# A change to a kernel

A Trainium2 kernel in raw Bass. Each change is traced through the code before it is run; then its result is given, and at the end why.

## The inputs

From the reference program:

~~~python
kernel_name = 'mk_xattn_ffn_d1_seqx_r2_16bc8c'
~~~

The reference program's inputs, by name, type and shape:

~~~text
x: float32 [4, 1024, 1024]
ctx_2048: float32 [4, 1024, 1024]
L0_ffn_pweight: float32 [1024, 1024, 4]
L0_ffn_nweight: float32 [1024, 1024, 4]
L0_ffn_exps: float32 [4]
L0_ffn_bexps: float32 [4]
L0_ffn_mask_weight: float32 [4]
L0_ffn_scale: float32 [1]
L0_ffn_pbias: float32 [1024, 4]
L0_ffn_nbias: float32 [1024, 4]
L0_ffn_biasscale: float32 [1]
~~~

## The kernel

This version passes the check below. Parts that the changes do not touch are left out, as marked.

~~~python
import math
from contextlib import ExitStack
import concourse.bass as bass
from concourse import mybir
ALU = mybir.AluOpType
ACT = mybir.ActivationFunctionType
AX_X = mybir.AxisListType.X
F32 = mybir.dt.float32
F16 = mybir.dt.float16
BF16 = mybir.dt.bfloat16
P = 128
B, SEQ, DM = 4, 1024, 1024
NT = SEQ // P
H, D = 16, 64
KT_N = DM // P
NBITS = 4
EPS = 1e-5
SCALE = D ** -0.5
LAG = 5
GROUP = 4
P_SHIFT = 10 * math.log(2)
MASKED = -1e30
ROUND = 1.5 * 2 ** 23
HPJ = [4, 4, 2, 2, 1, 1, 1, 1]
JPG = [GROUP // h for h in HPJ]
JOBS = [H // h for h in HPJ]
JOB0 = [sum(JOBS[:i]) for i in range(NT + 1)]
HEAD_STRIDE = [128, 256, 512, 512, 1024, 1024, 1024, 1024]
def has_linear(b, i):
    return not (isinstance(b, int) and b == 0 and i < LAG)
def has_weights(b, i):
    return isinstance(b, int) and b == 0 and i < 4
def weight_tiles_after(i, g):
    k = 4 * i + g
    return ([(k - 3) // 2] if k % 2 and k >= 3 else []) + ([7] if k == 15 else [])
def looped(i):
    return max(3 * JPG[i], JOBS[i] - 2)
def uses_of(first):
    b = 0 if first else 1
    seq = [("S", 0, 0)]
    for i in range(NT):
        seq += [("S", i, 1), ("S", i, 2), ("QT", i)]
        seq += [("KT", i)] if i < NT - 1 else []
        seq += [("YT", i)] if has_linear(b, i) else []
        for g in range(3):
            seq += [("S", i, q + 1) for q in steps_of_group(i, g) if q + 1 < JOBS[i]]
            seq += [("WT", o) for o in weight_tiles_after(i, g)] if has_weights(b, i) else []
        seq += [("S", i, q + 1) for q in range(3 * JPG[i] + 2, JOBS[i]) if q + 1 < JOBS[i]]
        if i < NT - 1:
            seq += [("S", i + 1, 0)]
            seq += [("WT", o) for o in weight_tiles_after(i, 3)] if has_weights(b, i) else []
            seq += [("FFN", i)] if has_linear(b, i) else []
        else:
            seq += [("KT", i)] + ([("FFN", i)] if has_linear(b, i) else [])
    return {u: n for n, u in enumerate(seq)}
def steps_of_group(i, g):
    return range(JPG[i] * g + 2, JPG[i] * g + JPG[i] + 2)
USE_FIRST, USE_LATER = uses_of(True), uses_of(False)
USE_BASE = 3
USE_LATER_BASE = USE_BASE + len(USE_FIRST)
class Use:
    def __init__(self, const, run=0):
        self.const, self.run = const, run
        self.slot = const % 2
        self.filled = const + run + 1
        self.released = const - const % 2 + 2 + run
        self.free = const - const % 2 + run
        self.wait_free = not (isinstance(run, int) and const + run < 2)
def use(b, *key):
    if isinstance(b, int) and b == 0:
        return Use(USE_BASE + USE_FIRST[key])
    return Use(USE_LATER_BASE - len(USE_LATER) + USE_LATER[key], len(USE_LATER) * b)
class Job:
    def __init__(self, b, i, s, g=0):
        self.b, self.i, self.s, self.g = b, i, s, g
        static = isinstance(g, int)
        q = JPG[i] * g + s
        self.heads = HPJ[i]
        self.blocks = self.heads * (i + 1)
        self.chunks = (self.blocks + 3) // 4
        self.keys = (i + 1) * P
        self.head0 = GROUP * g + HPJ[i] * s
        self.number = b * JOB0[NT] + JOB0[i] + q
        self.par = (q if static else s) % 2
        self.number1 = b * (JOB0[NT] - JOBS[0]) + JOB0[i] - JOBS[0] + q
        if static:
            self.use = use(b, "S", i, q) if q < JOBS[i] else None
        else:
            base = use(b, "S", i, 3)
            self.use = Use(base.const + s - 3, base.run + JPG[i] * g)
    def chunk_number(self, c):
        return self.number1 if c else self.number
def first_job(b, i):
    if i < NT:
        return Job(b, i, 0)
    j = Job(b, 0, 0)
    j.number = b * JOB0[NT] + JOB0[NT]
    j.use = Use(USE_LATER_BASE) if isinstance(b, int) and b == 0 else Use(
        USE_LATER_BASE, len(USE_LATER) * b)
    return j
def group_loop(eng, b, i, body):
    if JPG[i] == 1 or has_weights(b, i):
        for g in range(3):
            body(g)
    else:
        alike = 3 if JPG[i] > 2 else 2
        with eng.Fori(0, alike) as g:
            body(g)
        for g in range(alike, 3):
            body(g)
def batches(eng, section):
    for i in range(NT):
        section(0, i)
    with eng.Fori(1, B) as b:
        for i in range(NT):
            section(b, i)
def build(nc, x, ctx_in, pweight, nweight, exps, bexps, mask_weight, scale, pbias, nbias, biasscale, out):
# ... lines 118 to 120 left out
    WCH = 256
    NWCH = DM // WCH
    pw_t = pweight.rearrange("(o p) (c k) n -> o c p (k n)", p=P, k=WCH)
    nw_t = nweight.rearrange("(o p) (c k) n -> o c p (k n)", p=P, k=WCH)
    with ExitStack() as stack:
        def sb(name, shape, dt):
            return stack.enter_context(nc.sbuf_tensor(name, shape, dt))
        def sem(name):
            return stack.enter_context(nc.semaphore(name))
        wt = sb("wt", [P, 2, KT_N, DM], F16)
        v16 = sb("v16", [P, NT, H, 2 * D], F16)
        kt16 = sb("kt16", [P, NT, H, P], F16)
# ... lines 133 to 172 left out
        slot = stack.enter_context(nc.psum_tensor("slot", [P, 2, 1024], F32))
        ptb = stack.enter_context(nc.psum_tensor("ptb", [P, 2, 512], F32))
        oacc = stack.enter_context(nc.psum_tensor("oacc", [P, 8 * 2 * D], F32))
# ... lines 176 to 205 left out
        def tile(b, i):
            return NT * b + i
        def dve_wait_apart(column, s, value):
            nc.vector.wait_ge(s, value)
            nc.vector.memset(gate[:, column:column + 1], 0.0)
        def pool_wait_apart(column, s, value):
            nc.gpsimd.wait_ge(s, value)
            nc.gpsimd.tensor_tensor(gate[:, column:column + 1], half_neg[:, :], half_neg[:, :], ALU.add)
        block = stack.enter_context(nc.Block())
        @block.sync
        def _(sp):
            def load_x(b, k, t):
                if not (isinstance(t, int) and t < NT):
                    sp.wait_ge(xb_ready, t - NT + 1)
                src = x_t[t] if isinstance(t, int) else x_t[bass.ds(t % (B * NT), 1)].rearrange("a p d -> (a p) d")
                sp.dma_start(ring[:, k % NT, :], src).then_inc(x_in[k % 4], 16)
            def load_c(b, k, t):
                if not (isinstance(t, int) and t == 0):
                    sp.wait_ge(c_lo, t)
                src = c_t[t] if isinstance(t, int) else c_t[bass.ds(t % (B * NT), 1)].rearrange("a p d -> (a p) d")
                sp.dma_start(cin[:, :], src).then_inc(c_in[k % 2], 16)
            def keep_v(t, i, pv):
                sp.wait_ge(c_lo, t + 1)
                if pv is not None:
                    sp.wait_ge(pv_done, pv)
                sp.dma_start(v16[:, i % NT], c16[:, i % 2]).then_inc(v_in[i % 2], 16)
            def swap(u, i):
                sp.wait_ge(slot_released[u.slot], u.released)
                sp.dma_start(qs[0:D, i % 2], qt[D:P, i % 2]).then_inc(qs_in[i % 2], 16)
                sp.dma_start(qs[D:P, i % 2], qt[0:D, i % 2]).then_inc(qs_in[i % 2], 16)
            def load_w(n):
                if n >= 4:
                    sp.wait_ge(w_step, NBITS * (n - 3))
                sp.dma_start(pairs[n % 4][0], pw_t[n // NWCH, n % NWCH]).then_inc(w_in[n % 4], 16)
                sp.dma_start(pairs[n % 4][1], nw_t[n // NWCH, n % NWCH]).then_inc(w_in[n % 4], 16)
# ... lines 241 to 252 left out
            load_c(0, 1, 1)
            swap(Use(1), 0)
            keep_v(0, 0, None)
            def section(b, i):
                t = tile(b, i)
                load_x(b, i + 3, t + 3)
                load_c(b, i + 2, t + 2)
                if isinstance(b, int) and b == 0 and i == 4:
                    sp.wait_ge(w_step, NBITS * 32)
                if i < NT - 1:
                    keep_v(t + 1, i + 1, None)
                swap(use(b, "QT", i), i + 1)
                if i == NT - 1:
                    keep_v(t + 1, i + 1, b * JOB0[NT] + JOB0[NT])
                if has_weights(b, i):
                    for n in range(8 * i + 4, min(8 * i + 12, 32)):
                        load_w(n)
                if has_linear(b, i):
                    store(use(b, "FFN", i), t - LAG, i - LAG)
            def store(u, t, k):
                sp.wait_ge(slot_released[u.slot], u.released)
                dst = out_t[t] if isinstance(t, int) else out_t[bass.ds(t, 1)].rearrange("a p d -> (a p) d")
                sp.dma_start(dst, xb[:, k % 2, :]).then_inc(out_done[k % 2], 16)
            batches(sp, section)
            for k in range(LAG):
# ... lines 278 to 282 left out
        def _(pe):
            def take(u):
                if u.wait_free:
                    pe.wait_ge(slot_released[u.slot], u.free)
            def scores(j):
                i = j.i
                take(j.use)
                for hh in range(j.heads):
                    h = j.head0 + hh
                    base = hh * HEAD_STRIDE[i]
                    for w in range((i + 4) // 4):
                        blocks = min(4, i + 1 - 4 * w)
                        dst = slot[:, j.use.slot, base + 512 * w:base + 512 * w + blocks * P]
                        keys = kt16[:, 4 * w:4 * w + blocks, h, :]
                        diagonal = 4 * w + blocks == i + 1
                        pe.matmul(dst, qt[:, i % 2, h, :], keys, start=True, stop=False, skip_group_check=True)
                        last = pe.matmul(dst, qs[:, i % 2, h, :], keys, start=False, stop=not diagonal,
                                         skip_group_check=True)
                        if diagonal:
                            dst = slot[:, j.use.slot, base + i * P:base + (i + 1) * P]
                            last = pe.matmul(dst, idb[:, :], maskb[:, :], start=False, stop=True,
                                             skip_group_check=True)
                last.then_inc(slot_filled, 1)
            def scores_of_new_tile(b, i, j):
                for name in ("QT", "KT"):
                    u = use(b, name, i)
                    if u.slot != j.use.slot:
                        pe.wait_ge(slot_released[u.slot], u.released)
                n = (i + 1) // 2 + 1 + 4 * b
                pe.wait_ge(qs_in[(i + 1) % 2], 32 * n)
                scores(j)
            def transpose_p(j):
                pe.wait_ge(slot_released[j.use.slot], j.use.released)
                for c in range(j.chunks):
                    n = j.chunk_number(c)
                    if not (isinstance(n, int) and n == 0):
                        pe.wait_ge(lo_ready[c], n)
                    for k in range(4 * c, min(4 * c + 4, j.blocks)):
                        last = pe.transpose(ptb[:, c, (k - 4 * c) * P:(k - 4 * c + 1) * P],
                                            p32[:, j.par, k * P:(k + 1) * P], id32[:, :])
                    last.then_inc(pt_filled[c], 1)
            def values(j, g):
                i = j.i
                first_of_group = (j.s % JPG[i] == 0) if isinstance(j.g, int) else j.s == 0
                gn = 4 * tile(j.b, i) + g
                if first_of_group and not (isinstance(gn, int) and gn < 2):
                    pe.wait_ge(osb_ready, gn - 1)
                for c in range(j.chunks):
                    pe.wait_ge(lo_ready[c], j.chunk_number(c) + 1)
                for hh in range(j.heads):
                    h = j.head0 + hh
                    k0 = (HPJ[i] * j.s + hh) % GROUP
                    at = (g % 2) * (GROUP * 2 * D) + k0 * 2 * D
                    for blk in range(i + 1):
                        k = hh * (i + 1) + blk
                        cols = slice(k * P, (k + 1) * P)
                        pe.matmul(oacc[:, bass.ds(at, 2 * D)], pt_hi[:, j.par, cols], v16[:, blk, h, :],
                                  start=blk == 0, stop=False, skip_group_check=True)
                        last = pe.matmul(oacc[:, bass.ds(at, D)], pt_lo[:, j.par, cols], v16[:, blk, h, 0:D],
                                         start=False, stop=blk == i, skip_group_check=True)
                last.then_inc(pv_done, 1)
            def turn(u, src):
                take(u)
                for k in range(16):
                    last = pe.transpose(slot16[:, u.slot, k, :], src(k), id16[:, :])
                last.then_inc(slot_filled, 1)
            def turn_q(u, t):
                pe.wait_ge(q_lo, t + 1)
                turn(u, lambda k: q16[:, k, :])
            def turn_k(u, t, i):
                pe.wait_ge(c_lo, t + 1)
                turn(u, lambda k: c16[:, i % 2, k, :])
            def turn_y(u, t):
                pe.wait_ge(y_lo, t + 1)
                turn(u, lambda k: y16[:, k // KT_N, k % KT_N, :])
            def linear(u, turned, yt):
                take(u)
                if turned.slot != u.slot:
                    pe.wait_ge(slot_released[turned.slot], turned.released)
                terms = ((0, 0), (1, 0), (0, 1))
                for half in range(2):
                    for n, (a, c) in enumerate(terms):
                        for k in range(KT_N):
                            last = pe.matmul(slot[:, u.slot, half * 512:half * 512 + 512], yt[:, a, k, :],
                                             wt[:, c, k, half * 512:half * 512 + 512],
                                             start=n == 0 and k == 0, stop=n == len(terms) - 1 and k == KT_N - 1)
                last.then_inc(slot_filled, 1)
            pe.wait_ge(pool_const, 10)
            pe.wait_ge(bias_step, 18)
            for j in range(8):
                last = pe.matmul(slot[:, 0, j * P:(j + 1) * P], ones32[:, :], bdiag[:, j, :], start=True, stop=True)
            last.then_inc(slot_filled, 1)
            turn_q(Use(1), 0)
            turn_k(Use(2), 0, 0)
            for u in (Use(1), Use(2)):
                pe.wait_ge(slot_released[u.slot], u.released)
            pe.wait_ge(qs_in[0], 32)
            scores(Job(0, 0, 0))
            def section(b, i):
                t = tile(b, i)
                def step(j, g):
                    in_loop = not isinstance(j.g, int)
                    q = None if in_loop else JPG[i] * j.g + j.s
                    if in_loop or q + 1 < JOBS[i]:
                        scores(Job(b, i, j.s + 1, j.g))
                    if in_loop or q >= 2:
                        values(Job(b, i, j.s - 2, j.g), g)
                    if in_loop or q < JOBS[i]:
                        transpose_p(j)
                def ffn():
                    if has_linear(b, i):
                        linear(use(b, "FFN", i), use(b, "YT", i), yt)
                def turn_weights(g):
                    for o in weight_tiles_after(i, g) if has_weights(b, i) else []:
                        pe.wait_ge(w_lo, o + 1)
                        turn(use(b, "WT", o), lambda k: y16[:, k // KT_N, k % KT_N, :])
                step(Job(b, i, 0), 0)
                step(Job(b, i, 1), 0)
                pe.wait_ge(v_in[i % 2], 16 * (i // 2 + 1 + 4 * b))
                turn_q(use(b, "QT", i), t + 1)
                if i < NT - 1:
                    turn_k(use(b, "KT", i), t + 1, i + 1)
                if has_linear(b, i):
                    turn_y(use(b, "YT", i), t - LAG)
                def body(g):
                    for s in range(2, JPG[i] + 2):
                        step(Job(b, i, s, g), g)
                    if isinstance(g, int):
                        turn_weights(g)
                group_loop(pe, b, i, body)
                for q in range(3 * JPG[i] + 2, JOBS[i]):
                    step(Job(b, i, q), 3)
                if i < NT - 1:
                    for q in range(looped(i), JOBS[i] - 1):
                        values(Job(b, i, q), 3)
                    scores_of_new_tile(b, i, first_job(b, i + 1))
                    turn_weights(3)
                    ffn()
                    values(Job(b, i, JOBS[i] - 1), 3)
                else:
                    turn_k(use(b, "KT", i), t + 1, i + 1)
                    for q in range(looped(i), JOBS[i]):
                        values(Job(b, i, q), 3)
                    ffn()
                    scores_of_new_tile(b, i, first_job(b, i + 1))
            batches(pe, section)
            turn_y(end_turned(0), B * NT - LAG)
            for k in range(LAG):
                if k < LAG - 1:
                    turn_y(end_turned(k + 1), B * NT - LAG + k + 1)
                linear(end_linear(k), end_turned(k), end_yt[k % 2])
        @block.scalar
        def _(act):
            def exponentials(j):
                act.wait_ge(mx_ready, j.number + 1)
                nc.scalar.activation(nb[:, j.par, 0:j.heads], mx[:, j.par, 0:j.heads], ACT.Copy, bias=P_SHIFT,
                                     scale=-SCALE).then_inc(nb_ready, 1)
                act.wait_ge(nb_ready, j.number + 1)
                for hh in range(j.heads):
                    base = hh * HEAD_STRIDE[j.i]
                    last = nc.scalar.activation(
                        p32[:, j.par, hh * j.keys:(hh + 1) * j.keys], slot[:, j.use.slot, base:base + j.keys],
                        ACT.Exp, bias=nb[:, j.par, hh:hh + 1], scale=SCALE,
                        accum_out=rowsum[:, j.i % 2, bass.ds(j.head0 + hh, 1)])
                last.then_inc(slot_released[j.use.slot], 2)
            def high_parts(j):
                if not (isinstance(j.number, int) and j.number < 2):
                    act.wait_ge(pv_done, j.number - 1)
                for c in range(j.chunks):
                    act.wait_ge(pt_filled[c], j.chunk_number(c) + 1)
                    n = (min(4 * c + 4, j.blocks) - 4 * c) * P
                    nc.scalar.copy(pt_hi[:, j.par, 512 * c:512 * c + n], ptb[:, c, 0:n]).then_inc(hi_ready[c], 1)
            def output(b, i, g, pv):
                gn = 4 * tile(b, i) + g
                if not (isinstance(gn, int) and gn == 0):
                    act.wait_ge(osb_added, gn)
                act.wait_ge(pv_done, pv)
                nc.scalar.copy(osb[:, :, :].rearrange("p k c -> p (k c)"),
                               oacc[:, bass.ds((g % 2) * GROUP * 2 * D, GROUP * 2 * D)]).then_inc(osb_ready, 1)
            def take_first_half(u, dst):
                act.wait_ge(slot_filled, u.filled)
                nc.scalar.copy(dst, slot16[:, u.slot, 0:8, :]).then_inc(slot_released[u.slot], 1)
            def q_split(t, i, turned):
                act.wait_ge(q_norm, t + 1)
                if turned is not None:
                    act.wait_ge(slot_filled, turned.filled)
                nc.scalar.copy(q16[:, :, 0:D], norm32[:, :].rearrange("p (h d) -> p h d", d=D)).then_inc(q_hi, 1)
            def c_split(t, i, turned, n_in):
                act.wait_ge(c_in[i % 2], 16 * n_in)
                if turned is not None:
                    act.wait_ge(slot_filled, turned.filled)
                    act.wait_ge(v_in[i % 2], 16 * (n_in - 1))
                nc.scalar.copy(c16[:, i % 2, :, 0:D], cin[:, :].rearrange("p (h d) -> p h d", d=D)
                               ).then_inc(c_hi, 1)
            def y_split(t, turned):
                act.wait_ge(y_norm, t + 1)
                if turned is not None:
                    act.wait_ge(slot_filled, turned.filled)
                nc.scalar.copy(y16[:, 0, :, :], norm32[:, :].rearrange("p (k c) -> p k c", c=P)).then_inc(y_hi, 1)
            act.wait_ge(small_in, 16 * 7)
            nc.scalar.activation(coef, small[:, 8:12], ACT.Tanh, scale=0.5).then_inc(coef_tanh, 1)
            c_split(0, 0, None, 1)
            q_split(0, 0, None)
            act.wait_ge(slot_filled, 1)
            nc.scalar.copy(bias_row[:, :].rearrange("p (q j) -> p j q", j=8)[:, 0:4, :],
                           slot[:, 0, 0:512].rearrange("p (j q) -> p j q", j=4)).then_inc(slot_released[0], 1)
            take_first_half(Use(1), qt[:, 0, 0:8, :])
            take_first_half(Use(2), kt16[:, 0, 0:8, :])
            c_split(1, 1, None, 1)
            q_split(1, 1, Use(1))
            exponentials(Job(0, 0, 0))
            def section(b, i):
                first = isinstance(b, int) and b == 0
                t = tile(b, i)
                jobs0 = b * JOB0[NT] + JOB0[i]
                def prepare():
                    if i > 0:
                        c_turned = use(b, "KT", i - 1)
                    elif first:
                        c_turned = Use(2)
                    else:
                        c_turned = Use(USE_LATER_BASE - len(USE_LATER) - 2, len(USE_LATER) * b)
                    c_split(t + 2, i + 2, c_turned, (i + 2) // 2 + 1 + 4 * b)
                    q_split(t + 2, i + 2, use(b, "QT", i))
                    if has_linear(b, i + 1):
                        y_split(t - LAG + 1, None if not has_linear(b, i) else use(b, "YT", i))
                def weights_high(o):
                    act.wait_ge(w_step, NBITS * NWCH * (o + 1))
                    if o > 0:
                        act.wait_ge(slot_filled, use(0, "WT", o - 1).filled)
                    nc.scalar.copy(y16[:, 0, :, :], w32.rearrange("p (k c) -> p k c", c=P)).then_inc(w_hi, 1)
                def weights(g):
                    k = 4 * i + g
                    for n in (2 * k, 2 * k + 1):
                        act.wait_ge(w_in[n % 4], 32 * (n // 4 + 1))
                        for half in pairs[n % 4]:
                            last = nc.scalar.activation(half, half, ACT.Tanh, scale=0.5)
                        last.then_inc(th_ready, 1)
                    if k % 2 == 0 and k >= 2:
                        weights_high((k - 2) // 2)
                    for o in weight_tiles_after(i, g):
                        if o == 7:
                            weights_high(7)
                        take_first_half(use(b, "WT", o), wt[:, 0, :, o * P:(o + 1) * P])
                def step(j):
                    in_loop = not isinstance(j.g, int)
                    q = None if in_loop else JPG[i] * j.g + j.s
                    if in_loop or q < JOBS[i]:
                        high_parts(j)
                    if in_loop or q + 1 < JOBS[i]:
                        exponentials(Job(b, i, j.s + 1, j.g))
                step(Job(b, i, 0))
                step(Job(b, i, 1))
                take_first_half(use(b, "QT", i), qt[:, (i + 1) % 2, 0:8, :])
                if i < NT - 1:
                    take_first_half(use(b, "KT", i), kt16[:, (i + 1) % NT, 0:8, :])
                if has_linear(b, i):
                    take_first_half(use(b, "YT", i), yt[:, 0, :, :])
                def body(g):
                    for s in range(2, JPG[i] + 2):
                        step(Job(b, i, s, g))
                    output(b, i, g, jobs0 + JPG[i] * (g + 1))
                    if has_weights(b, i):
                        weights(g)
                group_loop(act, b, i, body)
                for q in range(3 * JPG[i] + 2, JOBS[i]):
                    step(Job(b, i, q))
                if i < NT - 1:
                    exponentials(first_job(b, i + 1))
                    prepare()
                    if has_weights(b, i):
                        weights(3)
                    output(b, i, 3, jobs0 + JOBS[i])
                else:
                    take_first_half(use(b, "KT", i), kt16[:, (i + 1) % NT, 0:8, :])
                    output(b, i, 3, jobs0 + JOBS[i])
                    prepare()
                    exponentials(first_job(b, i + 1))
            batches(act, section)
            for k in range(LAG):
                take_first_half(end_turned(k), end_yt[k % 2][:, 0, :, :])
                if k < LAG - 1:
                    y_split(B * NT - LAG + k + 1, end_turned(k))
        @block.vector
        def _(dve):
            def maxima(j):
                dve.wait_ge(slot_filled, j.use.filled)
                if not (isinstance(j.number, int) and j.number < 2):
                    dve.wait_ge(nb_ready, j.number - 1)
                src = slot[:, j.use.slot, :].rearrange("p (h c) -> p h c", c=HEAD_STRIDE[j.i])
                nc.vector.tensor_reduce(mx[:, j.par, 0:j.heads], src[:, 0:j.heads, 0:j.keys], AX_X, ALU.max
                                        ).then_inc(mx_ready, 1)
            def low_parts(j):
                for c in range(j.chunks):
                    dve.wait_ge(hi_ready[c], j.chunk_number(c) + 1)
                    n = (min(4 * c + 4, j.blocks) - 4 * c) * P
                    cols = slice(512 * c, 512 * c + n)
                    nc.vector.tensor_tensor(pt_lo[:, j.par, cols], ptb[:, c, 0:n], pt_hi[:, j.par, cols],
                                            ALU.subtract).then_inc(lo_ready[c], 1)
            def reciprocals(b, i, g, pv):
                gn = 4 * tile(b, i) + g
                if not (isinstance(gn, int) and gn == 0):
                    dve.wait_ge(att_ready, gn)
                dve.wait_ge(pv_done, pv)
                nc.vector.reciprocal(rinv[:, :], rowsum[:, i % 2, bass.ds(GROUP * g, GROUP)]).then_inc(rinv_ready, 1)
            def take_second_half(u, dst):
                dve.wait_ge(slot_filled, u.filled)
                nc.vector.tensor_copy(dst, slot16[:, u.slot, 8:16, :]).then_inc(slot_released[u.slot], 1)
            def moments(k, t, src, s_stats, s_mv, s_rs):
                if not (isinstance(t, int) and t == 0):
                    dve.wait_ge(s_rs, 3 * t)
                for half in range(2):
                    nc.vector.bn_stats(stats[:, k, 6 * half:6 * half + 6], src[:, 512 * half:512 * half + 512]
                                       ).then_inc(s_stats, 1)
                dve_wait_apart(k, s_stats, 2 * t + 2)
                nc.vector.bn_aggr(mv[:, k, :], stats[:, k, :]).then_inc(s_mv, 1)
            def q_moments(t, i, n_in):
                dve.wait_ge(x_in[i % 4], 16 * n_in)
                moments(0, t, ring[:, i % NT, :], q_stats, q_mv, q_rs)
            def q_split(t):
                dve.wait_ge(q_hi, t + 1)
                nc.vector.tensor_tensor(q16[:, :, D:2 * D], norm32[:, :].rearrange("p (h d) -> p h d", d=D),
                                        q16[:, :, 0:D], ALU.subtract).then_inc(q_lo, 1)
            def c_split(t, i):
                dve.wait_ge(c_hi, t + 1)
                nc.vector.tensor_tensor(c16[:, i % 2, :, D:2 * D], cin[:, :].rearrange("p (h d) -> p h d", d=D),
                                        c16[:, i % 2, :, 0:D], ALU.subtract).then_inc(c_lo, 1)
            def y_moments(t, i):
                dve.wait_ge(x1_ready, 4 * t + 4)
                moments(1, t, ring[:, i % NT, :], y_stats, y_mv, y_rs)
            def y_split(t):
                dve.wait_ge(y_hi, t + 1)
                nc.vector.tensor_tensor(y16[:, 1, :, :], norm32[:, :].rearrange("p (k c) -> p k c", c=P),
                                        y16[:, 0, :, :], ALU.subtract).then_inc(y_lo, 1)
            def result(u, t, i):
                dve.wait_ge(slot_filled, u.filled)
                dve.wait_ge(xb_ready, t + 1)
                nc.vector.tensor_tensor(xb[:, i % 2, :], slot[:, u.slot, :], xb[:, i % 2, :], ALU.add
                                        ).then_inc(slot_released[u.slot], 2)
            steps = [0]
            def bias_link(ins):
                steps[0] += 1
                ins.then_inc(bias_step, 1)
                dve.wait_ge(bias_step, steps[0])
            dve.wait_ge(coef_tanh, 1)
            bias_link(nc.vector.tensor_scalar(coef, coef, 0.5, 0.5, ALU.mult, ALU.add))
# ... lines 629 to 631 left out
            bit = bits[:, 0, :].rearrange("p (j n) -> p j n", n=NBITS)
            bias_link(nc.vector.tensor_scalar(bvec[:, :], bit[:, :, 0], small[:, 4:5], None, ALU.mult))
            for n in range(1, NBITS):
                bias_link(nc.vector.scalar_tensor_tensor(bvec[:, :], bit[:, :, n], small[:, 4 + n:5 + n], bvec[:, :],
                                                         ALU.mult, ALU.add))
            levels = float(2 ** NBITS - 1)
            bias_link(nc.vector.tensor_scalar(bvec[:, :], bvec[:, :], 1.0, -1.0, ALU.min, ALU.max))
            bias_link(nc.vector.tensor_scalar(bvec[:, :], bvec[:, :], levels, ROUND, ALU.mult, ALU.add))
            bias_link(nc.vector.tensor_scalar(bvec[:, :], bvec[:, :], ROUND, 1.0 / levels, ALU.subtract, ALU.mult))
            bias_link(nc.vector.tensor_scalar(bvec[:, :], bvec[:, :], small[:, 13:14], None, ALU.mult))
            assert steps[0] == 12
            dve.wait_ge(pool_const, 10)
            for j in range(8):
                ins = nc.vector.tensor_scalar(bdiag[:, j, :], id32[:, :], bvec[:, j:j + 1], None, ALU.mult)
                if j >= 2:
                    ins.then_inc(bias_step, 1)
# ... lines 648 to 651 left out
            q_moments(0, 0, 1)
            c_split(0, 0)
            q_split(0)
            take_second_half(Use(1), qt[:, 0, 8:16, :])
            take_second_half(Use(2), kt16[:, 0, 8:16, :])
            q_moments(1, 1, 1)
            c_split(1, 1)
            q_split(1)
            maxima(Job(0, 0, 0))
            def section(b, i):
                t = tile(b, i)
                jobs0 = b * JOB0[NT] + JOB0[i]
                def prepare():
                    q_moments(t + 2, i + 2, (i + 2) // 4 + 1 + 2 * b)
                    if has_linear(b, i + 1):
                        y_moments(t - LAG + 1, i - LAG + 1)
                    c_split(t + 2, i + 2)
                    q_split(t + 2)
                    if has_linear(b, i + 1):
                        y_split(t - LAG + 1)
                def weights_sum(n):
# ... lines 673 to 675 left out
                    dve.wait_ge(d_ready, n + 1)
                    if c == 0 and n > 0:
                        dve.wait_ge(w_lo, n // NWCH)
                    nc.vector.tensor_scalar(dst, diff[:, :, 0], coef[:, 0:1], None, ALU.mult).then_inc(w_step, 1)
                    for k in range(1, NBITS):
                        dve.wait_ge(w_step, NBITS * n + k)
                        nc.vector.scalar_tensor_tensor(dst, diff[:, :, k], coef[:, k:k + 1], dst,
                                                       ALU.mult, ALU.add).then_inc(w_step, 1)
                def weights_low(o):
                    dve.wait_ge(w_hi, o + 1)
                    nc.vector.tensor_tensor(y16[:, 1, :, :], w32.rearrange("p (k c) -> p k c", c=P),
                                            y16[:, 0, :, :], ALU.subtract).then_inc(w_lo, 1)
                def weights(g):
                    k = 4 * i + g
                    if k % 2 and k >= 3:
                        weights_low((k - 3) // 2)
                    for n in (2 * k - 2, 2 * k - 1) if k else ():
                        weights_sum(n)
                    for o in weight_tiles_after(i, g):
                        if o == 7:
                            weights_sum(30)
                            weights_sum(31)
                            weights_low(7)
                        take_second_half(use(b, "WT", o), wt[:, 1, :, o * P:(o + 1) * P])
                def step(j):
                    in_loop = not isinstance(j.g, int)
                    q = None if in_loop else JPG[i] * j.g + j.s
                    if in_loop or q + 1 < JOBS[i]:
                        maxima(Job(b, i, j.s + 1, j.g))
                    if in_loop or q < JOBS[i]:
                        low_parts(j)
                def ffn():
                    if has_linear(b, i):
                        result(use(b, "FFN", i), t - LAG, i - LAG)
                step(Job(b, i, 0))
                step(Job(b, i, 1))
                take_second_half(use(b, "QT", i), qt[:, (i + 1) % 2, 8:16, :])
                if i < NT - 1:
                    take_second_half(use(b, "KT", i), kt16[:, (i + 1) % NT, 8:16, :])
                if has_linear(b, i):
                    take_second_half(use(b, "YT", i), yt[:, 1, :, :])
                def body(g):
                    for s in range(2, JPG[i] + 2):
                        step(Job(b, i, s, g))
                    reciprocals(b, i, g, jobs0 + JPG[i] * (g + 1))
                    if has_weights(b, i):
                        weights(g)
                group_loop(dve, b, i, body)
                for q in range(3 * JPG[i] + 2, JOBS[i]):
                    step(Job(b, i, q))
                if i < NT - 1:
                    maxima(first_job(b, i + 1))
                    prepare()
                    if has_weights(b, i):
                        weights(3)
                    ffn()
                    reciprocals(b, i, 3, jobs0 + JOBS[i])
                else:
                    take_second_half(use(b, "KT", i), kt16[:, (i + 1) % NT, 8:16, :])
                    reciprocals(b, i, 3, jobs0 + JOBS[i])
                    prepare()
                    ffn()
                    maxima(first_job(b, i + 1))
            batches(dve, section)
            for k in range(LAG):
                t = B * NT - LAG + k
                if k < LAG - 1:
                    y_moments(t + 1, t + 1)
                take_second_half(end_turned(k), end_yt[k % 2][:, 1, :, :])
                if k < LAG - 1:
                    y_split(t + 1)
                if k > 0:
# ... lines 748 to 750 left out
        def _(pool):
            def deviation(k, t, s_mv, s_rs):
                pool_wait_apart(2 + 3 * k, s_mv, t + 1)
                nc.gpsimd.tensor_scalar(rstd[:, k, 0:1], mv[:, k, 1:2], EPS, None, ALU.add).then_inc(s_rs, 1)
                pool.wait_ge(s_rs, 3 * t + 1)
                nc.gpsimd.tensor_tensor(rstd[:, k, 1:2], rstd[:, k, 0:1], half_neg[:, :], ALU.pow).then_inc(s_rs, 1)
                pool_wait_apart(3 + 3 * k, s_rs, 3 * t + 2)
                nc.gpsimd.tensor_scalar(rstd[:, k, 2:3], mv[:, k, 0:1], rstd[:, k, 1:2], -1.0, ALU.mult, ALU.mult
                                        ).then_inc(s_rs, 1)
            def normalise(k, t, src, last_reader, done):
                if last_reader is not None:
                    pool.wait_ge(*last_reader)
                pool_wait_apart(4 + 3 * k, (q_rs, y_rs)[k], 3 * t + 3)
                nc.gpsimd.tensor_scalar(norm32[:, :], src, rstd[:, k, 1:2], rstd[:, k, 2:3], ALU.mult, ALU.add
                                        ).then_inc(done, 1)
            def add_attention(b, i, g):
                gn = 4 * tile(b, i) + g
                pool.wait_ge(osb_ready, gn + 1)
                if not (isinstance(gn, int) and gn == 0):
                    pool.wait_ge(x1_ready, gn)
                nc.gpsimd.tensor_tensor(att[:, :, :], osb[:, :, 0:D], osb[:, :, D:2 * D], ALU.add).then_inc(osb_added, 1)
                pool.wait_ge(osb_added, gn + 1)
                pool.wait_ge(rinv_ready, gn + 1)
                nc.gpsimd.tensor_tensor(att[:, :, :], att[:, :, :], rinv[:, :].unsqueeze(2).to_broadcast([P, GROUP, D]),
                                        ALU.mult).then_inc(att_ready, 1)
                pool.wait_ge(att_ready, gn + 1)
                dst = ring[:, i % NT, bass.ds(GROUP * D * g, GROUP * D)]
                nc.gpsimd.tensor_tensor(dst, dst, att[:, :, :].rearrange("p h d -> p (h d)"), ALU.add
                                        ).then_inc(x1_ready, 1)
            def add_bias(t, i, n_out):
                if n_out is not None:
                    pool.wait_ge(out_done[i % 2], 16 * n_out)
                nc.gpsimd.tensor_tensor(xb[:, i % 2, :], ring[:, i % NT, :], bias_row[:, :], ALU.add
                                        ).then_inc(xb_ready, 1)
# ... lines 785 to 791 left out
            for m in (id32, id16, idb):
                nc.gpsimd.affine_select(out=m[:, :], in_=m[:, :], compare_op=ALU.not_equal, fill=1.0, base=0,
                                        pattern=[[-1, P]], channel_multiplier=1).then_inc(pool_const, 1)
            nc.gpsimd.affine_select(out=maskb[:, :], in_=maskb[:, :], compare_op=ALU.is_ge, fill=MASKED, base=0,
                                    pattern=[[-1, P]], channel_multiplier=1).then_inc(pool_const, 1)
            deviation(0, 0, q_mv, q_rs)
# ... lines 798 to 800 left out
            def section(b, i):
                t = tile(b, i)
                def prepare():
                    deviation(0, t + 2, q_mv, q_rs)
                    normalise(0, t + 2, ring[:, (i + 2) % NT, :],
                              (y_lo, t - LAG + 1) if has_linear(b, i) else (q_lo, t + 2), q_norm)
                    if has_linear(b, i + 1):
                        u = t - LAG + 1
                        deviation(1, u, y_mv, y_rs)
                        normalise(1, u, ring[:, (i - LAG + 1) % NT, :], (q_lo, t + 3), y_norm)
                        add_bias(u, i - LAG + 1,
                                 4 * b + (i - LAG + 1) // 2 if has_linear(b, i - 1) else None)
                def weights(g):
                    for n in (8 * i + 2 * g, 8 * i + 2 * g + 1):
                        pool.wait_ge(th_ready, n + 1)
                        nc.gpsimd.tensor_tensor(pairs[n % 4][0], pairs[n % 4][0], pairs[n % 4][1], ALU.subtract
                                                ).then_inc(d_ready, 1)
                def body(g):
                    add_attention(b, i, g)
                    if has_weights(b, i):
                        weights(g)
                group_loop(pool, b, i, body)
                if i < NT - 1:
                    prepare()
                    if has_weights(b, i):
                        weights(3)
                    add_attention(b, i, 3)
                else:
                    add_attention(b, i, 3)
                    prepare()
            batches(pool, section)
            for k in range(LAG - 1):
                t = B * NT - LAG + k + 1
                deviation(1, t, y_mv, y_rs)
                normalise(1, t, ring[:, t % NT, :], (y_lo, t), y_norm)
                add_bias(t, t, t // 2)
END_USE = USE_LATER_BASE + (B - 1) * len(USE_LATER) + 1
def end_turned(k):
    return Use(END_USE + max(2 * k - 1, 0))
def end_linear(k):
    return Use(END_USE + min(2 * k + 2, 2 * LAG - 1))
_INS = ['x', 'ctx_2048', 'L0_ffn_pweight', 'L0_ffn_nweight', 'L0_ffn_exps', 'L0_ffn_bexps', 'L0_ffn_mask_weight',
        'L0_ffn_scale', 'L0_ffn_pbias', 'L0_ffn_nbias', 'L0_ffn_biasscale']
def kernel(**inputs):
    import numpy as _np
    import concourse.bacc as _bacc
# ... lines 847 to 849 left out
    for name in _INS:
        a = _np.ascontiguousarray(inputs[name])
        arrays[f"in_{name}_dram"] = a
        args.append(nc.dram_tensor(f"in_{name}_dram", a.shape, mybir.dt.from_np(a.dtype), kind="ExternalInput").ap())
    args.append(nc.dram_tensor("out_0_dram", (B, SEQ, DM), F32, kind="ExternalOutput").ap())
    build(nc, *args)
    r = _run(nc, [arrays], core_ids=[0])
    return r.results[0]["out_0_dram"]
~~~

## The check

Each version is built for the chip and then run in the instruction-level simulator with its race detector on. The run must end, and the outputs must be finite and agree with the reference within bounds. A version can fail by a data race, a semaphore race, a deadlock, NaN or inf, wrong values, a read of memory that it has not written, or a refusal by the build. The simulator fills memory that was never written with NaN and refuses most reads of bytes that still belong to an earlier tile.

## Change 1, to the kernel above

~~~diff
--- before.py
+++ after.py
@@ -37,26 +37,31 @@
     return max(3 * JPG[i], JOBS[i] - 2)
 def uses_of(first):
     b = 0 if first else 1
-    seq = [("S", 0, 0)]
+    seq = []
+    def scores_ahead(i, steps):
+        return [("S", *ahead(i, q)) for q in steps if ahead(i, q)]
     for i in range(NT):
-        seq += [("S", i, 1), ("S", i, 2), ("QT", i)]
+        seq += scores_ahead(i, range(2)) + [("QT", i)]
         seq += [("KT", i)] if i < NT - 1 else []
         seq += [("YT", i)] if has_linear(b, i) else []
         for g in range(3):
-            seq += [("S", i, q + 1) for q in steps_of_group(i, g) if q + 1 < JOBS[i]]
+            seq += scores_ahead(i, steps_of_group(i, g))
             seq += [("WT", o) for o in weight_tiles_after(i, g)] if has_weights(b, i) else []
-        seq += [("S", i, q + 1) for q in range(3 * JPG[i] + 2, JOBS[i]) if q + 1 < JOBS[i]]
+        seq += scores_ahead(i, range(3 * JPG[i] + 2, JOBS[i]))
         if i < NT - 1:
-            seq += [("S", i + 1, 0)]
             seq += [("WT", o) for o in weight_tiles_after(i, 3)] if has_weights(b, i) else []
             seq += [("FFN", i)] if has_linear(b, i) else []
         else:
-            seq += [("KT", i)] + ([("FFN", i)] if has_linear(b, i) else [])
+            seq += [("KT", i), ("S", NT, 0), ("S", NT, 1)] + ([("FFN", i)] if has_linear(b, i) else [])
     return {u: n for n, u in enumerate(seq)}
 def steps_of_group(i, g):
     return range(JPG[i] * g + 2, JPG[i] * g + JPG[i] + 2)
+def ahead(i, q):
+    if q + 2 < JOBS[i]:
+        return i, q + 2
+    return (i + 1, q + 2 - JOBS[i]) if q < JOBS[i] and i < NT - 1 else None
 USE_FIRST, USE_LATER = uses_of(True), uses_of(False)
-USE_BASE = 3
+USE_BASE = 5
 USE_LATER_BASE = USE_BASE + len(USE_FIRST)
 class Use:
     def __init__(self, const, run=0):
@@ -67,9 +72,13 @@
         self.free = const - const % 2 + run
         self.wait_free = not (isinstance(run, int) and const + run < 2)
 def use(b, *key):
+    if key[:2] == ("S", 0) and key[2] < 2:
+        return Use(USE_BASE - 2 + key[2]) if isinstance(b, int) and b == 0 else use_before(b, "S", NT, key[2])
     if isinstance(b, int) and b == 0:
         return Use(USE_BASE + USE_FIRST[key])
     return Use(USE_LATER_BASE - len(USE_LATER) + USE_LATER[key], len(USE_LATER) * b)
+def use_before(b, *key):
+    return Use(USE_LATER_BASE - 2 * len(USE_LATER) + USE_LATER[key], len(USE_LATER) * b)
 class Job:
     def __init__(self, b, i, s, g=0):
         self.b, self.i, self.s, self.g = b, i, s, g
@@ -86,18 +95,24 @@
         if static:
             self.use = use(b, "S", i, q) if q < JOBS[i] else None
         else:
-            base = use(b, "S", i, 3)
-            self.use = Use(base.const + s - 3, base.run + JPG[i] * g)
+            base = use(b, "S", i, 4)
+            self.use = Use(base.const + s - 4, base.run + JPG[i] * g)
     def chunk_number(self, c):
         return self.number1 if c else self.number
-def first_job(b, i):
-    if i < NT:
-        return Job(b, i, 0)
-    j = Job(b, 0, 0)
-    j.number = b * JOB0[NT] + JOB0[NT]
-    j.use = Use(USE_LATER_BASE) if isinstance(b, int) and b == 0 else Use(
-        USE_LATER_BASE, len(USE_LATER) * b)
+def next_job(b, i, q):
+    if i < NT - 1:
+        return Job(b, i + 1, q)
+    j = Job(b, 0, q)
+    j.number = b * JOB0[NT] + JOB0[NT] + q
+    j.use = use(b, "S", NT, q)
     return j
+def job_ahead(b, i, s, g=0):
+    if not isinstance(g, int):
+        return Job(b, i, s + 2, g)
+    q = JPG[i] * g + s
+    if ahead(i, q) is None:
+        return None
+    return Job(b, i, s + 2, g) if q + 2 < JOBS[i] else next_job(b, i, q + 2 - JOBS[i])
 def group_loop(eng, b, i, body):
     if JPG[i] == 1 or has_weights(b, i):
         for g in range(3):
@@ -378,13 +393,17 @@
                 pe.wait_ge(slot_released[u.slot], u.released)
             pe.wait_ge(qs_in[0], 32)
             scores(Job(0, 0, 0))
+            scores(Job(0, 0, 1))
             def section(b, i):
                 t = tile(b, i)
                 def step(j, g):
                     in_loop = not isinstance(j.g, int)
                     q = None if in_loop else JPG[i] * j.g + j.s
-                    if in_loop or q + 1 < JOBS[i]:
-                        scores(Job(b, i, j.s + 1, j.g))
+                    coming = job_ahead(b, i, j.s, j.g)
+                    if coming and not in_loop and q + 2 == JOBS[i]:
+                        scores_of_new_tile(b, i, coming)
+                    elif coming:
+                        scores(coming)
                     if in_loop or q >= 2:
                         values(Job(b, i, j.s - 2, j.g), g)
                     if in_loop or q < JOBS[i]:
@@ -393,7 +412,7 @@
                     if has_linear(b, i):
                         linear(use(b, "FFN", i), use(b, "YT", i), yt)
                 def turn_weights(g):
-                    for o in weight_tiles_after(i, g) if has_weights(b, i) else []:
+                    for o in weight_tiles_after(i, g) if has_weights(b, i) else ():
                         pe.wait_ge(w_lo, o + 1)
                         turn(use(b, "WT", o), lambda k: y16[:, k // KT_N, k % KT_N, :])
                 step(Job(b, i, 0), 0)
@@ -410,21 +429,19 @@
                     if isinstance(g, int):
                         turn_weights(g)
                 group_loop(pe, b, i, body)
+                if i == NT - 1:
+                    turn_k(use(b, "KT", i), t + 1, i + 1)
                 for q in range(3 * JPG[i] + 2, JOBS[i]):
                     step(Job(b, i, q), 3)
-                if i < NT - 1:
-                    for q in range(looped(i), JOBS[i] - 1):
-                        values(Job(b, i, q), 3)
-                    scores_of_new_tile(b, i, first_job(b, i + 1))
-                    turn_weights(3)
-                    ffn()
-                    values(Job(b, i, JOBS[i] - 1), 3)
-                else:
-                    turn_k(use(b, "KT", i), t + 1, i + 1)
-                    for q in range(looped(i), JOBS[i]):
-                        values(Job(b, i, q), 3)
-                    ffn()
-                    scores_of_new_tile(b, i, first_job(b, i + 1))
+                if i == NT - 1:
+                    scores_of_new_tile(b, i, next_job(b, i, 0))
+                for q in range(looped(i), JOBS[i] - 1):
+                    values(Job(b, i, q), 3)
+                if i == NT - 1:
+                    scores(next_job(b, i, 1))
+                turn_weights(3)
+                ffn()
+                values(Job(b, i, JOBS[i] - 1), 3)
             batches(pe, section)
             turn_y(end_turned(0), B * NT - LAG)
             for k in range(LAG):
@@ -491,6 +508,7 @@
             c_split(1, 1, None, 1)
             q_split(1, 1, Use(1))
             exponentials(Job(0, 0, 0))
+            exponentials(Job(0, 0, 1))
             def section(b, i):
                 first = isinstance(b, int) and b == 0
                 t = tile(b, i)
@@ -498,10 +516,8 @@
                 def prepare():
                     if i > 0:
                         c_turned = use(b, "KT", i - 1)
-                    elif first:
-                        c_turned = Use(2)
                     else:
-                        c_turned = Use(USE_LATER_BASE - len(USE_LATER) - 2, len(USE_LATER) * b)
+                        c_turned = Use(2) if first else use_before(b, "KT", NT - 1)
                     c_split(t + 2, i + 2, c_turned, (i + 2) // 2 + 1 + 4 * b)
                     q_split(t + 2, i + 2, use(b, "QT", i))
                     if has_linear(b, i + 1):
@@ -529,8 +545,8 @@
                     q = None if in_loop else JPG[i] * j.g + j.s
                     if in_loop or q < JOBS[i]:
                         high_parts(j)
-                    if in_loop or q + 1 < JOBS[i]:
-                        exponentials(Job(b, i, j.s + 1, j.g))
+                    if job_ahead(b, i, j.s, j.g):
+                        exponentials(job_ahead(b, i, j.s, j.g))
                 step(Job(b, i, 0))
                 step(Job(b, i, 1))
                 take_first_half(use(b, "QT", i), qt[:, (i + 1) % 2, 0:8, :])
@@ -545,19 +561,17 @@
                     if has_weights(b, i):
                         weights(g)
                 group_loop(act, b, i, body)
+                if i == NT - 1:
+                    take_first_half(use(b, "KT", i), kt16[:, (i + 1) % NT, 0:8, :])
                 for q in range(3 * JPG[i] + 2, JOBS[i]):
                     step(Job(b, i, q))
-                if i < NT - 1:
-                    exponentials(first_job(b, i + 1))
-                    prepare()
-                    if has_weights(b, i):
-                        weights(3)
-                    output(b, i, 3, jobs0 + JOBS[i])
-                else:
-                    take_first_half(use(b, "KT", i), kt16[:, (i + 1) % NT, 0:8, :])
-                    output(b, i, 3, jobs0 + JOBS[i])
-                    prepare()
-                    exponentials(first_job(b, i + 1))
+                if i == NT - 1:
+                    exponentials(next_job(b, i, 0))
+                    exponentials(next_job(b, i, 1))
+                prepare()
+                if has_weights(b, i):
+                    weights(3)
+                output(b, i, 3, jobs0 + JOBS[i])
             batches(act, section)
             for k in range(LAG):
                 take_first_half(end_turned(k), end_yt[k % 2][:, 0, :, :])
@@ -658,6 +672,7 @@
             c_split(1, 1)
             q_split(1)
             maxima(Job(0, 0, 0))
+            maxima(Job(0, 0, 1))
             def section(b, i):
                 t = tile(b, i)
                 jobs0 = b * JOB0[NT] + JOB0[i]
@@ -700,8 +715,8 @@
                 def step(j):
                     in_loop = not isinstance(j.g, int)
                     q = None if in_loop else JPG[i] * j.g + j.s
-                    if in_loop or q + 1 < JOBS[i]:
-                        maxima(Job(b, i, j.s + 1, j.g))
+                    if job_ahead(b, i, j.s, j.g):
+                        maxima(job_ahead(b, i, j.s, j.g))
                     if in_loop or q < JOBS[i]:
                         low_parts(j)
                 def ffn():
@@ -721,21 +736,18 @@
                     if has_weights(b, i):
                         weights(g)
                 group_loop(dve, b, i, body)
+                if i == NT - 1:
+                    take_second_half(use(b, "KT", i), kt16[:, (i + 1) % NT, 8:16, :])
                 for q in range(3 * JPG[i] + 2, JOBS[i]):
                     step(Job(b, i, q))
-                if i < NT - 1:
-                    maxima(first_job(b, i + 1))
-                    prepare()
-                    if has_weights(b, i):
-                        weights(3)
-                    ffn()
-                    reciprocals(b, i, 3, jobs0 + JOBS[i])
-                else:
-                    take_second_half(use(b, "KT", i), kt16[:, (i + 1) % NT, 8:16, :])
-                    reciprocals(b, i, 3, jobs0 + JOBS[i])
-                    prepare()
-                    ffn()
-                    maxima(first_job(b, i + 1))
+                if i == NT - 1:
+                    maxima(next_job(b, i, 0))
+                    maxima(next_job(b, i, 1))
+                prepare()
+                if has_weights(b, i):
+                    weights(3)
+                ffn()
+                reciprocals(b, i, 3, jobs0 + JOBS[i])
             batches(dve, section)
             for k in range(LAG):
                 t = B * NT - LAG + k
@@ -820,21 +832,17 @@
                     if has_weights(b, i):
                         weights(g)
                 group_loop(pool, b, i, body)
-                if i < NT - 1:
-                    prepare()
-                    if has_weights(b, i):
-                        weights(3)
-                    add_attention(b, i, 3)
-                else:
-                    add_attention(b, i, 3)
-                    prepare()
+                prepare()
+                if has_weights(b, i):
+                    weights(3)
+                add_attention(b, i, 3)
             batches(pool, section)
             for k in range(LAG - 1):
                 t = B * NT - LAG + k + 1
                 deviation(1, t, y_mv, y_rs)
                 normalise(1, t, ring[:, t % NT, :], (y_lo, t), y_norm)
                 add_bias(t, t, t // 2)
-END_USE = USE_LATER_BASE + (B - 1) * len(USE_LATER) + 1
+END_USE = USE_LATER_BASE + (B - 1) * len(USE_LATER)
 def end_turned(k):
     return Use(END_USE + max(2 * k - 1, 0))
 def end_linear(k):
~~~

### Trace

1. Hunks in order.
- `uses_of`, `ahead`, `USE_BASE = 5`: scores run two jobs ahead; the order of `slot` uses changes.
- `use`, `use_before`: the keys for the first two jobs of tile 0.
- `Job`, `next_job`, `job_ahead`: the looped base is now S4; touches the `slot_filled` and `slot_released` values.
- PE: `step` issues job q+2, through `scores_of_new_tile` when q+2 == JOBS; the tail is reordered; touches `slot`, `qt`, `qs`, `kt16`, `qs_in`.
- ACT: two exponentials ahead (`p32`, `nb`, `rowsum`); the tail is unified.
- DVE: two maxima ahead (`mx`); tail unified.
- Pool: at i = 7 `prepare` now precedes `add_attention(b, i, 3)`.
- `END_USE` loses its +1.

2. Use counts. JOBS = 4,4,8,8,16,16,16,16, sum 88. USE_LATER: 88 S (86 plus S NT 0 and 1), 8 QT, 8 KT, 8 YT, 8 FFN = 120, which is even, so slot parity holds over b. USE_FIRST: 88+16+3+3+8 WT = 118, so USE_LATER_BASE = 123. The start uses are 0 bias, 1 turn_q, 2 turn_k, 3 and 4 scores. The last use at b=3 is 123-120+119+360 = 482, and END_USE = 123+360 = 483. Consistent.

3. `use_before` at b=1: 123-240+k+120 = 3+k. The tail KT7, S NT0, S NT1, FFN7 gives 119 to 122. In USE_FIRST the same tail sits at 5+114 = 119 onward. The two agree.

4. Does the looped base break for s=2,3 at g=0? With order S2,S3,QT,KT,YT,S4, `base.const + s - 4` names KT and YT, not S2 and S3. `transpose_p(j)` then waits for the release of KT. ACT takes KT after `exponentials` of jobs 2 and 3 in its FIFO, so the `p32` data is ready. `scores` of job 4 has already taken that slot, so the wait is met. No fault.

5. Does `exponentials` of q+2 overwrite `p32[:, par]` of q too early? `high_parts(j)` runs first and waits `pt_filled[c]` for every chunk of j, so the transposes have read it. For `mx`, `dve.wait_ge(nb_ready, j.number - 1)` with number n+2 gives n+1, so job n's read is done. `rowsum` of tile i+1 has the other parity, and `reciprocals` of tile i-1 precede its maxima on DVE. All three close.

6. `kt16[:, 0]` at i=7: KT is filled after S15 on PE, and matmuls complete in program order, so the old keys have been read. That closes on `turn_k` standing after the group loop.

7. `scores_of_new_tile` has moved earlier, so what feeds its `pe.wait_ge(qs_in[(i + 1) % 2], 32 * n)`? The DMA of `swap(use(b, "QT", i), i + 1)` does, on the sync queue.
Tile 0 (b=0, i=0): JPG=1, so g=0 has only s=2, q=2. `ahead(0, 2)` is (1, 0), and q+2 == 4 == JOBS. n = 0+1 = 1: qs_in[1] must reach 32. In section 0 the sync queue issues load_x, load_c, keep_v, swap, and only then `load_w`. The swap comes ahead of the weights, so this passes.

8. Tile 1 (b=0, i=1): JPG=1, JOBS=4. In body g=0, s=2, q=2, `job_ahead` gives job (2,0), and PE calls `scores_of_new_tile(0, 1, ...)`. n = (1+1)//2+1 = 2, so it waits qs_in[0] >= 64. Printed increments to qs_in[0]: the initial `swap(Use(1), 0)` gives 32; `swap(QT 0, 1)` goes to qs_in[1]; `swap(QT 1, 2)` in section 1 brings it to 64. So PE needs the sync queue to get through section 0.

9. Sync section 0 ends with `for n in range(8 * i + 4, min(8 * i + 12, 32))`, n = 4..11, each with `sp.wait_ge(w_step, NBITS * (n - 3))`. That is 4 for n=4, 24 for n=9, 28 for n=10, 32 for n=11. The wait stands in the issuing sequencer, so nothing later on this queue issues until it is met.

10. Who raises `w_step`? DVE `weights_sum(n)`, four increments each (one, then k=1..3). DVE `weights(g)` calls `for n in (2 * k - 2, 2 * k - 1) if k else ()`, k = 4i+g. Section 0: k=1 does 0,1; k=2 does 2,3; k=3 does 4,5. w_step is 24 at the end of section 0. `load_w(10)` needs 28, which only `weights_sum(6)` gives, at k=4, that is i=1, g=0. Lines 673 to 675 inside `weights_sum` are left out, but the calls and increments are printed.

11. What stands before that call on DVE? Body g=0 of section 1 runs `step(Job(b, i, 2, 0))` first, then reciprocals, then `weights(g)`. `step` now does `maxima(job_ahead(...))` for job (2,0), whose first line is `dve.wait_ge(slot_filled, j.use.filled)`. That fill is the `last.then_inc(slot_filled, 1)` of the very scores in step 8.

12. The cycle:
- DVE maxima (2,0) waits for PE scores (2,0).
- PE waits for qs_in[0] >= 64.
- The sync queue must issue `swap(QT 1, 2)`, which lies behind `load_w(10)` and `load_w(11)`.
- `load_w(10)` waits w_step >= 28.
- w_step 28 comes from DVE `weights_sum(6)`, behind the maxima of (2,0).

Could `slot_filled` reach its value otherwise? It counts PE uses in order, and PE stands still before this one. Could another queue issue the swap? Printed swaps are only on `sp`, and the start-up swap is already counted. Sync lines 241 to 252 run before section 0 and could not do it: QT 1 is turned in section 1.

13. Was this order safe before? The removed tail issued the new tile's scores after the group loop, and DVE took `maxima(first_job(b, i + 1))` after all three bodies. By then weights(0) of tile 1 had run sums 6 and 7, w_step was 32, and the sync queue went on. The two-ahead schedule removes exactly that.

14. Does something stop the run before section 1? Section 0: scores (1,0) and (1,1) go out, g=1 and g=2 follow, `prepare` needs no held DMA (load_c for tile 2 and load_x for tile 3 precede the weights), and WT 0 takes the slot released by `exponentials` of (1,0). PE then enters section 1; its v_in[1] >= 16 comes from keep_v(1), before `load_w`. `turn_k` for tile 2 needs c_lo 3, from DVE prepare in section 0. So the run reaches the cycle.

15. Tail at i=7, briefly: `add_bias` needs out_done[1] of the store in section 6, and load_c for t+2 is issued ahead of the keep_v that waits for `pv_done`. No cycle there.

16. Weighing. The use numbering, the parities and the reuse of `p32`, `mx` and `rowsum` hold. The cycle in tile 1 of batch 0 does not depend on timing: every link is a semaphore wait or queue order. No race or wrong value is found ahead of it. The forecast is that the run stops, with PE at qs_in, DVE at slot_filled and the sync queue at w_step.

Verdict before the run: it deadlocks (chance of passing: 3 in 100).

### Result

The version deadlocked.

~~~text
DeadlockException: Deadlock detected!
simulate(): machine quiescent with 5 timeline(s) still parked — deadlock:
  Core 0: PE waits for SP, SP waits for DVE, DVE waits for PE.
  The program has branches, so an instruction said to be still to come may never run.
  Core 0: PE is stuck at I-817 (EventSemaphore, just before kernel.py:313): qs_in0 (Sem108) is 32 and must be >= 64. SP I-116 (DMACopy, kernel.py:249) would add 16, but comes 7 instructions after I-105, where SP is stuck; 15 more instructions would add to it.
  Core 0: SP is stuck at I-105 (DMACopy, kernel.py:254): w_step (Sem152) is 24 and must be >= 28. DVE I-12228 (TensorScalarPtr, kernel.py:694) would add 1, but comes 6 instructions after I-12218, where DVE is stuck; 103 more instructions would add to it.
  Core 0: DVE is stuck at I-12218 (EventSemaphore, just before kernel.py:587): slot_filled (Sem117) is 16 and must be >= 17. PE I-823 (Matmult, kernel.py:318) would add 1, but comes 6 instructions after I-817, where PE is stuck; 168 more instructions would add to it.
  Core 0: PL is stuck at I-14973 (EventSemaphore, just before kernel.py:783): osb_ready (Sem130) is 4 and must be >= 5. ACT I-9359 (TensorCopy, kernel.py:477) would add 1, but comes 7 instructions after I-9348, where ACT is stuck; 41 more instructions would add to it.
  Core 0: ACT is stuck at I-9348 (EventSemaphore, just before kernel.py:471): pv_done (Sem128) is 4 and must be >= 5. PE I-842 (Matmult, kernel.py:356) would add 1, but comes 23 instructions after I-817, where PE is stuck; 103 more instructions would add to it.
~~~

## Trying a fix

Step 12 of the trace is this cycle: PE stands at qs_in0 32 of 64, SP at w_step 24 of 28 in load_w(10), DVE at slot_filled 16 of 17. The swap of section 1 must precede load_w(10) and load_w(11), without dropping a wait.

~~~diff
--- before.py
+++ after.py
@@ -281,5 +281,5 @@
                     keep_v(t + 1, i + 1, b * JOB0[NT] + JOB0[NT])
                 if has_weights(b, i):
-                    for n in range(8 * i + 4, min(8 * i + 12, 32)):
+                    for n in range(max(8 * i + 2, 4), min(8 * i + 10, 32)):
                         load_w(n)
                 if has_linear(b, i):
~~~

Section 0 now ends at load_w(9), whose 24 is reached before section 1, so the swap can go out. Sections 1 to 3 load 10-17, 18-25 and 26-31; the first two end at counts 56 and 88, met in their own sections. ACT still finds 8, 16 and 24 loaded beforehand. Left-out storage aliases and the untried later tiles, with their longer score lookahead, remain the risk, but no further cycle appears. Chance of passing: 80 in 100.

The patched version passed the check.

The run confirms the patch in the simulator; it was not run on a chip. It cures the cycle with every wait kept, and gives up some early issue of weight loads. Loads 18, 19, 26 and 27 move a section later too, which the cycle did not need, since sums 15 and 23 stand at g = 0 and the new tile's scores at g = 2. The cause's "must precede" holds for a repair on the sync queue alone.

## Why change 1 failed

Rule, from the code and the message: a queue's wait holds everything behind it, whether or not the later work needs what is waited for. The Trainium skill's DMA page agrees that a DMA's wait is held on the issuing sequencer.

The passing kernel had the same load range, but its new-tile scores and maxima came after all three bodies, so sums 6 and 7 had run. A chip would hang too (not run).

The trace in hindsight. Steps 8 to 12 decided it and hold. Step 14 is borne out: the run did reach section 1. Step 13 is loose in one count: `w_step` is 32 after `weights(0)` of tile 1, but after all three bodies the passing kernel has run sums 0 to 11 and it is 48. The conclusion of step 13 stands, since 32 was enough for `load_w(11)`.

Step 4 is too narrow: "names KT and YT" holds for the looped tiles below 7 that have a YT, which are tiles 5 and 6 of batch 0 and tiles 2 to 6 of the later batches. Tile 4 of batch 0 has no YT, so it names QT and KT; tile 7 of any batch has no KT before its S4, so it names QT and YT. Its conclusion survives, since the FIFO argument is the same.

Steps 2 and 3 recount correctly: 120, 118, 123, 483. The patched version keeps the new numbering and buffer reuse, and its pass bears out the conclusions of steps 2 to 6 and 15 in the simulator. Step 10 noted left-out lines of `weights_sum` but did not rest on them.

To carry over. When work is issued earlier on one engine, find the DMA that each moved wait needs, and check every wait ahead of it on the issuing queue against what the other engines have done by the new, earlier point.
